# A change to a kernel

A Trainium2 kernel in raw Bass. Each change is traced through the code before it is run; then its result is given, and at the end why.

## The inputs

From the reference program:

~~~python
kernel_name = 'mk_xattn_seq_d2_seqx_r2_b4c051'
~~~

The reference program's inputs, by name, type and shape:

~~~text
x: float32 [4, 1024, 512]
ctx_1024: float32 [4, 64, 512]
L0_xattn_Wq_s: float32 [16, 512, 32]
L0_xattn_bq_s: float32 [16, 32]
L0_xattn_Wk_s: float32 [16, 512, 32]
L0_xattn_bk_s: float32 [16, 32]
L0_xattn_Wv_s: float32 [16, 512, 32]
L0_xattn_bv_s: float32 [16, 32]
L0_xattn_W1: float32 [512, 512]
L0_xattn_b1: float32 [512]
L0_xattn_g1: float32 [512]
L0_xattn_be1: float32 [512]
L0_xattn_Wq_c: float32 [16, 512, 32]
L0_xattn_bq_c: float32 [16, 32]
L0_xattn_Wk_c: float32 [16, 512, 32]
L0_xattn_bk_c: float32 [16, 32]
L0_xattn_Wv_c: float32 [16, 512, 32]
L0_xattn_bv_c: float32 [16, 32]
L0_xattn_W2: float32 [512, 512]
L0_xattn_b2: float32 [512]
L0_xattn_g2: float32 [512]
L0_xattn_be2: float32 [512]
L0_xattn_g3: float32 [512]
L0_xattn_be3: float32 [512]
L0_xattn_Wf1: float32 [512, 2048]
L0_xattn_bf1: float32 [2048]
L0_xattn_Wf2: float32 [2048, 512]
L0_xattn_bf2: float32 [512]
L1_xattn_Wt: float32 [512, 512]
L1_xattn_bt: float32 [512]
L1_xattn_Wv: float32 [512, 512]
L1_xattn_bv: float32 [512]
L1_xattn_Wg: float32 [512, 1024]
L1_xattn_bg: float32 [512]
L1_xattn_gamma: float32 [512]
L1_xattn_beta: float32 [512]
~~~

## The kernel

This version passes the check below. Parts that the changes do not touch are left out, as marked.

~~~python
import numpy as np
import concourse.bass as bass
from concourse import mybir
from contextlib import ExitStack
F32 = mybir.dt.float32
F32R = mybir.dt.float32r
BF16 = mybir.dt.bfloat16
ALU = mybir.AluOpType
ACT = mybir.ActivationFunctionType
AX = mybir.AxisListType.X
NB, T, C, H, DH = 4, 1024, 512, 16, 32
S = 64
KT = 4
EPS = 1e-5
SCALE = 1.0 / (DH ** -0.5)
NEG = -1e30
class Queue:
    def __init__(self, sem):
        self.sem, self.n, self.items, self.seen = sem, 0, [], {}
    def wait(self, *tokens):
        for t in tokens:
            if isinstance(t, list):
                self.wait(*t)
            elif t is not None and self.seen.get(id(t[0]), 0) < t[1]:
                self.seen[id(t[0])] = t[1]
                self.items.append((None, t[0], t[1]))
    def op(self, fn, *tokens, inc=True):
        self.wait(*tokens)
        if not inc:
            self.items.append((fn, None, 0))
            return None
        self.n += 1
        self.items.append((fn, self.sem, 1))
        return (self.sem, self.n)
    def dma(self, lane, out, in_, *tokens):
        self.wait(*tokens)
        lane[1] += 16
        self.items.append((lambda e, o=out, i=in_: e.dma_start(o, i), lane[0], 16))
        return (lane[0], lane[1])
    def last(self):
        return (self.sem, self.n)
    def play(self, eng):
        for fn, sem, n in self.items:
            if fn is None:
                eng.wait_ge(sem, n)
            elif sem is None:
                fn(eng)
            else:
                fn(eng).then_inc(sem, n)
class Banks:
    def __init__(self, aps, group=1):
        self.aps, self.free, self.at = aps, [[] for _ in aps], 0
    def take(self):
        i = self.at % len(self.aps)
        self.at += 1
        return i, self.aps[i], self.free[i]
def merge(a, b, ta, tb):
    done = [0.0, 0.0]
    live = [a, b]
    while live[0] or live[1]:
        i = 0 if live[1] is None or (live[0] is not None and done[0] / ta <= done[1] / tb) else 1
        cost = next(live[i], None)
        if cost is None:
            live[i] = None
        else:
            done[i] += cost
def window(gens, lag, width=2):
    live = []
    gens = list(gens)
    while gens or live:
        if gens and (not live or (len(live) < width and live[-1][1] >= lag)):
            live.append([gens.pop(0), 0])
        for g in list(live):
            g[1] += 1
            if next(g[0], StopIteration) is StopIteration:
                live.remove(g)
def program(nc, A, out):
    top = ExitStack()
    with top:
        sem = lambda n: top.enter_context(nc.semaphore(n))
        pe, act, dve, pool, sp = [Queue(sem(n)) for n in ("s_pe", "s_act", "s_dve", "s_pool", "s_sp")]
        engines = [pe, act, dve, pool]
        lanes = {}
        def lane(name):
            if name not in lanes:
                lanes[name] = [sem("d_" + name), 0]
            return lanes[name]
        def sb(ctx, name, shape, dt=F32):
            return ctx.enter_context(nc.sbuf_tensor(name, shape, dt))
        psum = top.enter_context(nc.psum_tensor("psum", [128, 8, 512], F32))
        bank = [psum[:, i, :] for i in range(8)]
        sa_d = nc.dram_tensor("sa_d", [C, NB * T], F32, kind="Internal").ap()
        x2_d = nc.dram_tensor("x2_d", [NB * T, C], F32, kind="Internal").ap()
        x3_d = nc.dram_tensor("x3_d", [NB * T, C], F32, kind="Internal").ap()
        wh_d = nc.dram_tensor("wh_d", [C, C], F32, kind="Internal").ap()
        wl_d = nc.dram_tensor("wl_d", [C, C], F32, kind="Internal").ap()
        vp_d = nc.dram_tensor("vp_d", [NB, C], F32, kind="Internal").ap()
        wvp_d = nc.dram_tensor("wvp_d", [NB, C], F32, kind="Internal").ap()
        u_d = nc.dram_tensor("u_d", [NB, C], F32, kind="Internal").ap()
        gb_d = nc.dram_tensor("gb_d", [1, C], F32, kind="Internal").ap()
        cb_d = nc.dram_tensor("cb_d", [NB, 1], F32, kind="Internal").ap()
# ... lines 102 to 104 left out
        ident = sb(top, "ident", [128, 128])
        identb = sb(top, "identb", [128, 128], BF16)
        mask_ts = sb(top, "mask_ts", [128, 128], BF16)
# ... lines 108 to 112 left out
        sm4 = sb(top, "sm4", [128, NB, 8])
        cb = sb(top, "cb", [128, NB])
        R = {}
        z = pool.op(lambda e: e.memset(ident[:], 0.0))
        t_ident = pool.op(lambda e: e.affine_select(out=ident[:], in_=ident[:], compare_op=ALU.not_equal, fill=1.0,
                                                    base=0, pattern=[[-1, 128]], channel_multiplier=1), z)
# ... lines 119 to 133 left out
        def col(name, k):
            return cols[:, col_at[name] + k:col_at[name] + k + 1]
        def fence():
            done = [q.last() for q in engines if q.n] + [(l[0], l[1]) for l in lanes.values()]
            for q in engines + [sp]:
                q.wait(done)
        def split_weight(src, raw, raw_free, hi, lo, ln):
            t = sp.dma(lane(ln), raw, src.rearrange("(k p) n -> p k n", p=128), raw_free)
            a = act.op(lambda e: e.activation(hi, raw, ACT.Copy), t)
            d = dve.op(lambda e: e.tensor_tensor(lo, raw, hi.bitcast(F32), ALU.subtract), t, a)
            return [a, d]
        def three(dst, lhs, rhs, start, stop, *tokens):
            pe.wait(*tokens)
            (lh, ll), (rh, rl) = lhs, rhs
            pe.op(lambda e: e.matmul(dst, lh, rh, start=start, stop=False), inc=False)
            pe.op(lambda e: e.matmul(dst, lh, rl, start=False, stop=False), inc=False)
            return pe.op(lambda e: e.matmul(dst, ll, rh, start=False, stop=stop), inc=stop)
        def layer_stats(xs, toks, sm):
            nt = len(xs)
            mv = sm[:, 64:64 + 2 * nt].rearrange("p (t a) -> p t a", a=2)
            st = sm[:, 0:6 * nt].rearrange("p (t a) -> p t a", a=6)
            ta = []
            for i, x in enumerate(xs):
                ta.append(dve.op(lambda e, i=i, x=x: e.bn_stats(st[:, i, :], x), toks[i]))
            tb = [dve.op(lambda e, i=i: e.bn_aggr(mv[:, i, :], st[:, i, :]), ta[i]) for i in range(nt)]
            v, r, u = (sm[:, 96 + 8 * j:96 + 8 * j + nt] for j in range(3))
            t = dve.op(lambda e: e.tensor_scalar(v, mv[:, :, 1], EPS, None, ALU.add), tb)
            t = act.op(lambda e: e.activation(u, v, ACT.Sqrt), t)
            t = dve.op(lambda e: e.reciprocal(r, u), t)
            t = dve.op(lambda e: e.tensor_tensor(u, r, r, ALU.mult), t)
            t = dve.op(lambda e: e.tensor_tensor(u, u, v, ALU.mult), t)
            t = dve.op(lambda e: e.tensor_scalar(u, u, -0.5, 1.5, ALU.mult, ALU.add), t)
            t = dve.op(lambda e: e.tensor_tensor(r, r, u, ALU.mult), t)
            return mv, r, t
        def normalise(xs, outs, toks, mv, r, t):
            got = []
            for i, (x, o) in enumerate(zip(xs, outs)):
                got.append(dve.op(lambda e, i=i, x=x, o=o: e.tensor_scalar(
                    o, x, mv[:, i, 0:1], r[:, i:i + 1], ALU.subtract, ALU.mult), t, toks[i]))
            return got
        def transposed(xs, toks, ring, ys, yfree, g, be, hi, lo, free):
            nt = len(xs)
            got, last = [], None
            for k in range(KT):
                b, ps, bfree = ring.take()
                for i, x in enumerate(xs):
                    t = pe.op(lambda e, i=i, x=x, ps=ps, k=k: e.transpose(
                        ps[:, 128 * i:128 * i + 128], x[:, 128 * k:128 * k + 128], ident[:]),
                        bfree, toks[i], t_ident, inc=i == nt - 1)
                last = t
                y = ys[k % 2][:, 0:128 * nt]
                t = act.op(lambda e, y=y, ps=ps, k=k: e.activation(
                    y, ps[:, 0:128 * nt], ACT.Identity, bias=col(be, k), scale=col(g, k)), t, yfree[k % 2], t_cols)
                ring.free[b] = [t]
                a = dve.op(lambda e, y=y, k=k: e.tensor_copy(hi[:, k, :], y), t, free)
                d = dve.op(lambda e, y=y, k=k: e.tensor_tensor(
                    lo[:, k, :], y, hi[:, k, :].bitcast(F32), ALU.subtract), a, t)
                yfree[k % 2] = [d]
                got.append(d)
                yield None
            yield got, last
# ... lines 195 to 216 left out
            def native(m, n, lhs, rhs, *tokens):
                b, ps, bfree = ring.take()
                for k in range(KT):
                    t = pe.op(lambda e, k=k, ps=ps: e.matmul(ps[0:m, 0:n], lhs(k), rhs(k), start=k == 0, stop=k == 3),
                              bfree, *tokens, inc=k == 3)
                return b, ps, t
# ... lines 223 to 256 left out
        def phase1(ctx):
            W = {}
            for nm in ("q", "k", "v"):
                W[nm] = (sb(ctx, f"w{nm}h", [128, KT, C], F32R), sb(ctx, f"w{nm}l", [128, KT, C], F32R))
            er = sb(ctx, "er", [128, 8, 512])
            xr = sb(ctx, "xr", [128, 2, 512])
            ys = [sb(ctx, f"y{i}", [128, 256]) for i in range(2)]
            xh = sb(ctx, "xh", [128, KT, T], F32R)
            xl = sb(ctx, "xl", [128, KT, T], F32R)
            v = sb(ctx, "v", [128, 8, C])
            stage = [sb(ctx, f"stage{i}", [128, T], F32R) for i in range(4)]
            qs = [sb(ctx, f"qs{p}", [128, 4, T], F32R) for p in range(2)]
            ks = [sb(ctx, f"ks{p}", [128, 4, T], F32R) for p in range(2)]
            esum = [[sb(ctx, f"es{o}{i}", [128, 512]) for i in range(4)] for o in range(2)]
            ssb = sb(ctx, "ssb", [128, 512])
            sao = sb(ctx, "sao", [128, 512])
            mx = sb(ctx, "mx", [128, 160])
            ones = sb(ctx, "ones", [128, 32])
            t_ones = dve.op(lambda e: e.memset(ones[:], 1.0))
            t_mx0 = pool.op(lambda e: e.memset(mx[:], 0.0))
            oh = esum[0][0][96:128, 0:512].rearrange("p (i n) -> p i n", i=4)
            t = pool.op(lambda e: e.memset(oh, 0.0), t_mx0)
            t = pool.op(lambda e: e.affine_select(out=oh, in_=oh, compare_op=ALU.not_equal, fill=1.0, base=0,
                                                  pattern=[[-1, 4], [0, 128]], channel_multiplier=1), t)
            pool.wait(t)
            t_oh = [dve.op(lambda e, p=p, q=q: e.tensor_copy(
                ks[p][96:128, :, 128 * q:128 * q + 128], oh), t) for p in range(2) for q in range(8)]
            tw, rf = {}, [[], []]
            for j, nm in enumerate(("q", "k", "v")):
                tw[nm] = split_weight(A[f"W{nm}_s"], er[:, 4 * (j % 2):4 * (j % 2) + 4, :], rf[j % 2],
                                      W[nm][0][:], W[nm][1][:], f"raw{j % 2}")
                rf[j % 2] = tw[nm]
            ringB = Banks(bank[0:4])
            ringS = Banks(bank[4:6])
            ringO = Banks(bank[6:8])
            xfree = [[], []]
            yfree = [[], []]
            xhfree, vfree, stfree = [], [], []
            stack_free = [[], []]
            efree = [list(rf[i // 4]) for i in range(8)]
            esfree = [[[t_oh] for _ in range(4)] for _ in range(2)]
            ssfree, saofree = [], []
            mxfree = [t_mx0]
            state = {"e": 0, "o": 0, "fin": None}
            def gen_ln(b):
                got = []
                for qt in range(4):
                    toks = [sp.dma(lane(f"x{i}"), xr[:, i, :],
                                   x_d[b * T + qt * 256 + i * 128:b * T + qt * 256 + (i + 1) * 128, :], xfree[i])
                            for i in range(2)]
                    xs = [xr[:, i, :] for i in range(2)]
                    mv, r, t = layer_stats(xs, toks, small[:, 0, :])
                    yield 0.1
                    tn = normalise(xs, xs, toks, mv, r, t)
                    yield 0.1
                    ts = slice(256 * qt, 256 * qt + 256)
                    for step in transposed(xs, tn, ringB, ys, yfree, "g1", "be1", xh[:, :, ts], xl[:, :, ts], xhfree):
                        if step is None:
                            yield 1
                        else:
                            got.append(step[0])
                            for i in range(2):
                                xfree[i] = [step[1]]
                state["xn", b] = got
            def gen_proj(g):
                b, gg = divmod(g, 4)
                got = {}
                for c2 in range(2):
                    for w, nm in enumerate(("q", "k")):
                        bk, ps, bfree = ringB.take()
                        cs = slice(128 * gg, 128 * gg + 128)
                        ts = slice(512 * c2, 512 * c2 + 512)
                        for k in range(KT):
                            t = three(ps, (W[nm][0][:, k, cs], W[nm][1][:, k, cs]), (xh[:, k, ts], xl[:, k, ts]),
                                      k == 0, k == KT - 1, bfree, tw[nm], state["xn", b][2 * c2][k],
                                      state["xn", b][2 * c2 + 1][k])
                            yield 3
                        hi, lo = stage[2 * w][:, ts], stage[2 * w + 1][:, ts]
                        bias = col(f"b{nm}_s", gg)
                        a = act.op(lambda e, hi=hi, ps=ps, bias=bias: e.activation(
                            hi, ps, ACT.Identity, bias=bias, scale=1.0), t, stfree, t_cols)
                        d = dve.op(lambda e, hi=hi, lo=lo, ps=ps, bias=bias: e.scalar_tensor_tensor(
                            lo, ps, bias, hi.bitcast(F32), ALU.add, ALU.subtract), a, stfree)
                        ringB.free[bk] = [a, d]
                        got[w, c2] = [a, d]
                state["stage", g] = got
                if gg == 3:
                    xhfree[:] = [t]
            def stack(g):
                par = g % 2
                tl = {}
                for c2 in range(2):
                    ts = slice(512 * c2, 512 * c2 + 512)
                    for w, order in ((0, (0, 1, 0)), (1, (0, 0, 1))):
                        for r, part in enumerate(order):
                            tl[w, c2] = sp.dma(lane(f"stk{par}{w}{c2}"),
                                               (qs, ks)[w][par][32 * r:32 * r + 32, :, ts].bitcast(F32),
                                               stage[2 * w + part][:, ts].bitcast(F32),
                                               state["stage", g][w, c2], stack_free[par])
                stfree[:] = list(tl.values())
                state["stack", g] = tl
            def gen_max(g):
                par = g % 2
                tl = state["stack", g]
                tm = []
                for ti in range(8):
                    wd = 128 * (ti + 1)
                    per = 4 if ti < 2 else 2 if ti < 4 else 1
                    need = [tl[0, 0], tl[1, 0]] + ([tl[0, 1], tl[1, 1]] if ti >= 4 else [])
                    for h0 in range(0, 4, per):
                        b0, _, f0 = ringB.take()
                        b1, _, f1 = ringB.take()
                        pair = psum[:, b0:b0 + 2, :].rearrange("p a n -> p (a n)")
                        stride = 128 if ti == 0 else 256 if ti == 1 else 512
                        for u in range(per):
                            i = h0 + u
                            q = qs[par][0:96, i, 128 * ti:128 * ti + 128]
                            for c0 in range(0, wd, 512):
                                w = min(512, wd - c0)
                                at = u * stride + c0
                                diag = c0 + w == wd
                                pe.op(lambda e, q=q, i=i, at=at, w=w, c0=c0, pair=pair, diag=diag: e.matmul(
                                    pair[:, at:at + w], q, ks[par][0:96, i, c0:c0 + w], start=True, stop=not diag),
                                    need, f0, f1, inc=False)
                                if diag:
                                    t = pe.op(lambda e, at=at, w=w, pair=pair: e.matmul(
                                        pair[:, at + w - 128:at + w], identb[:], mask_ts[:], start=False, stop=True),
                                        t_consts, inc=u == per - 1)
                        src = pair[:, 0:per * stride].rearrange("p (u n) -> p u n", u=per)[:, :, 0:wd] if per > 1 else pair[:, 0:wd]
                        at = 96 + 4 * ti + h0
                        d = dve.op(lambda e, at=at, per=per, src=src: e.tensor_reduce(
                            mx[:, at:at + per], src, AX, ALU.max, negate=True), t, mxfree)
                        ringB.free[b0] = [d]
                        ringB.free[b1] = [d]
                        tm.append(d)
                        yield per * (wd + 128) / 512
                b0, _, f0 = ringB.take()
                b1, _, f1 = ringB.take()
                for ti in range(8):
                    t = pe.op(lambda e, ti=ti, b0=b0: e.transpose(
                        bank[b0 + ti // 4][:, 128 * (ti % 4):128 * (ti % 4) + 128], mx[:, 4 * ti:4 * ti + 128], ident[:]),
                        tm, f0, f1, t_ident, inc=ti == 7)
                mxfree[:] = [t]
                pair = psum[96:128, b0:b0 + 2, :].rearrange("p a n -> p (a n)")
                tq = [act.op(lambda e, i=i, pair=pair: e.activation(qs[par][96:128, i, :], pair, ACT.Copy),
                             t, stack_free[par]) for i in range(4)]
                ringB.free[b0] = ringB.free[b1] = [tq[3]]
                state["max", g] = tq
                yield 4
            def gen_v(b):
                got = []
                for st in range(8):
                    bk, ps, bfree = ringS.take()
                    for k in range(KT):
                        ss = slice(128 * st, 128 * st + 128)
                        t = three(ps, (xh[:, k, ss], xl[:, k, ss]), (W["v"][0][:, k, :], W["v"][1][:, k, :]),
                                  k == 0, k == KT - 1, bfree, tw["v"], state["xn", b][st // 2][k])
                        yield 3
                    d = act.op(lambda e, ps=ps, st=st: e.activation(v[:, st, :], ps, ACT.Copy), t, vfree)
                    ringS.free[bk] = [d]
                    got.append(d)
                    if st == 3:
                        finish()
                state["v", b] = got
            def finish():
                if state["fin"] is None:
                    return
                g, c2, o, ob, po, tsum, tpv = state["fin"]
                state["fin"] = None
                b, gg = divmod(g, 4)
                sbk, ps, sfree = ringS.take()
                for i in range(4):
                    t = pe.op(lambda e, i=i, ps=ps: e.matmul(ps[32 * i:32 * i + 32, :], ones[:], esum[o][i][:],
                                                             start=True, stop=True), tsum[i], sfree, t_ones)
                    esfree[o][i] = [t]
                a = dve.op(lambda e, ps=ps: e.reciprocal(ssb[:], ps), t, ssfree)
                ringS.free[sbk] = [a]
                d = dve.op(lambda e, po=po: e.tensor_tensor(sao[:], po, ssb[:], ALU.mult), a, tpv, saofree)
                ssfree[:] = [d]
                ringO.free[ob] = [d]
                t0 = b * T + c2 * 512
                saofree[:] = [sp.dma(lane("sa"), sa_d[128 * gg:128 * gg + 128, t0:t0 + 512], sao[:], d)]
            def gen_a(g):
                b, gg = divmod(g, 4)
                par = g % 2
                if gg == 0:
                    yield from gen_v(b)
                tv = state["v", b]
                tl, tq = state["stack", g], state["max", g]
                for c2 in range(2):
                    o = state["o"] % 2
                    state["o"] += 1
                    ob, po, ofree = ringO.take()
                    nj = 4 * c2 + 4
                    tsum = [None] * 4
                    pending = []
                    def products(i, jj, off, dst, slot, x, po, nj, o):
                        t = pe.op(lambda e: e.matmul(
                            po[32 * i:32 * i + 32, off:512], v[:, jj, 128 * gg + 32 * i:128 * gg + 32 * i + 32],
                            dst[:, off:512], start=jj == 0, stop=jj == nj - 1), x, tv[jj], ofree)
                        if jj == 0:
                            tsum[i] = t
                        else:
                            tsum[i] = pool.op(lambda e: e.tensor_tensor(
                                esum[o][i][:, off:512], esum[o][i][:, off:512], dst[:, off:512], ALU.add), tsum[i], x)
                            efree[slot] = [tsum[i], t]
                        return t
                    for j in range(nj):
                        off = max(0, 128 * (j - 4 * c2))
                        for i in range(4):
                            sbk, ps, sfree = ringS.take()
                            t = pe.op(lambda e, i=i, j=j, ps=ps, off=off, c2=c2: e.matmul(
                                ps[:, off:512], ks[par][:, i, 128 * j:128 * j + 128],
                                qs[par][:, i, 512 * c2 + off:512 * c2 + 512], start=True, stop=j < 4 * c2),
                                sfree, [tl[0, c2], tl[1, 0]] + ([tl[1, 1]] if j >= 4 else []), tq[i], t_oh, inc=j < 4 * c2)
                            if j >= 4 * c2:
                                t = pe.op(lambda e, ps=ps, off=off: e.matmul(
                                    ps[:, off:off + 128], identb[:], mask_st[:], start=False, stop=True), t_consts)
                            if j == 0:
                                dst, free, slot = esum[o][i], esfree[o][i], None
                            else:
                                slot = state["e"] % 8
                                state["e"] += 1
                                dst, free = er[:, slot, :], efree[slot]
                            x = act.op(lambda e, dst=dst, ps=ps, off=off: e.activation(
                                dst[:, off:512], ps[:, off:512], ACT.Exp, scale=SCALE), t, free)
                            ringS.free[sbk] = [x]
                            pending.append((i, j, off, dst, slot, x))
                            yield 1.2 * (512 - off) / 512
                            if i == 3 and len(pending) > 4:
                                for _ in range(4):
                                    tpv = products(*pending.pop(0), po, nj, o)
                                yield 4 * (512 - off) / 512
                        if j == 2:
                            finish()
                    while pending:
                        tpv = products(*pending.pop(0), po, nj, o)
                    yield 1
                    state["fin"] = (g, c2, o, ob, po, tsum, tpv)
                stack_free[par][:] = [t]
                if gg == 3:
                    vfree[:] = [tpv]
            def chain(*gens):
                for x in gens:
                    yield from x
            for x in chain(gen_ln(0), gen_proj(0)):
                pass
            stack(0)
            for x in chain(gen_proj(1), gen_max(0)):
                pass
            for g in range(16):
                todo, total = [], 0
                if g < 15:
                    stack(g + 1)
                if g + 2 < 16:
                    if (g + 2) % 4 == 0:
                        todo.append(gen_ln((g + 2) // 4))
                        total += 17
                    todo.append(gen_proj(g + 2))
                    total += 48
                if g < 15:
                    todo.append(gen_max(g + 1))
                    total += 49
                merge(gen_a(g), chain(*todo), 88 + (96 if g % 4 == 0 else 0), max(total, 1))
            finish()
            fence()
        def phase2(ctx):
            W = {}
# ... lines 525 to 544 left out
            def weight(j, nm):
                tw[nm] = split_weight(A[nm], raws[j], rfree[j], W[nm][0][:], W[nm][1][:], f"raw{j}")
                rfree[j] = tw[nm]
            weight(0, "W1")
            weight(1, "Wq_c")
            t_b1 = sp.dma(lane("b1"), b1b[:], A["b1"].partition_broadcast(128))
            t_b2 = sp.dma(lane("b2"), b2b[:], A["b2"].partition_broadcast(128))
            nm_ = [sb(ctx, f"nm{p}", [128, 16]) for p in range(2)]
            sm_ = [sb(ctx, f"sm{p}", [128, 16]) for p in range(2)]
            ringI = Banks(bank[0:3])
            xfree = [[[] for _ in range(4)] for _ in range(3)]
            F = {"s": [], "a": [], "y": [[], []], "q": [[], []]}
            Q, X = {}, {}
            def chunk(c):
                p, b = c % 3, c // 2
                t0 = 512 * c
                xs = [xt[p][:, i, :] for i in range(4)]
                ts_ = sp.dma(lane("cs"), sx[:], sa_d[:, t0:t0 + 512].rearrange("(k p) n -> p k n", p=128), F["s"])
                tx = [sp.dma(lane(f"cx{p}{i}"), xs[i], x_d[t0 + 128 * i:t0 + 128 * i + 128, :], xfree[p][i]) for i in range(4)]
                yield 0.1
                tsp = []
                for k in range(KT):
                    a = act.op(lambda e, k=k: e.activation(ah[:, k, :], sx[:, k, :], ACT.Identity, bias=col("bv_s", k),
                                                           scale=1.0), ts_, F["a"])
                    tsp.append(dve.op(lambda e, k=k: e.scalar_tensor_tensor(
                        al[:, k, :], sx[:, k, :], col("bv_s", k), ah[:, k, :].bitcast(F32), ALU.add, ALU.subtract), a))
                tb = [pool.op(lambda e, i=i: e.tensor_tensor(xs[i], xs[i], b1b[:], ALU.add), tx[i], t_b1) for i in range(4)]
                yield 0.1
                t1 = []
                for i in range(4):
                    bk, ps, bfree = ringI.take()
                    r = slice(128 * i, 128 * i + 128)
                    for k in range(KT):
                        t = three(ps, (ah[:, k, r], al[:, k, r]), (W["W1"][0][:, k, :], W["W1"][1][:, k, :]),
                                  k == 0, k == 3, bfree, tsp[k], tw["W1"])
                        yield 3
                    d = dve.op(lambda e, i=i, ps=ps: e.tensor_tensor(xs[i], ps, xs[i], ALU.add), t, tb[i])
                    ringI.free[bk] = [d]
                    t1.append(d)
                ta = t
                mv, r_, tr = layer_stats(xs, t1, small[:, 0, :])
                yield 0.1
                xn = [sx[:, i, :] for i in range(4)]
                tn = normalise(xs, xn, t1, mv, r_, tr)
                X[c] = [pool.op(lambda e, i=i: e.tensor_tensor(xs[i], xs[i], b2b[:], ALU.add), tn[i], t_b2) for i in range(4)]
                yield 0.1
                for step in transposed(xn, tn, ringI, ys, F["y"], "g2", "be2", ah, al, [ta]):
                    if step is None:
                        yield 2
                    else:
                        txn, tl = step
                F["s"] = [tl]
                tq = []
                qp = c % 2
                for m in range(4):
                    bk, ps, bfree = ringI.take()
                    for k in range(KT):
                        t = three(ps, tuple(W["Wq_c"][j][:, k, 128 * m:128 * m + 128] for j in range(2)),
                                  (ah[:, k, :], al[:, k, :]), k == 0, k == 3, bfree, txn[k], tw["Wq_c"])
                        yield 3
                    a = act.op(lambda e, m=m, ps=ps: e.activation(qh[qp][:, m, :], ps, ACT.Identity, bias=col("bq_c", m),
                                                                  scale=1.0), t, F["q"][qp])
                    d = dve.op(lambda e, m=m, ps=ps: e.scalar_tensor_tensor(
                        ql[qp][:, m, :], ps, col("bq_c", m), qh[qp][:, m, :].bitcast(F32), ALU.add, ALU.subtract),
                        a, F["q"][qp])
                    ringI.free[bk] = [a, d]
                    tq.append(d)
                F["a"] = [t]
                Q[c] = tq
# ... lines 614 to 626 left out
            t_kv = []
            def context():
                for m in range(4):
                    b, ps, bfree = ringT.take()
                    for k in range(KT):
                        t = pe.op(lambda e, m=m, k=k, ps=ps: e.matmul(
                            ps[:, 0:256], wkv[0][:, k, 128 * m:128 * m + 128], ct[:, k, :], start=k == 0, stop=k == 3),
                            t_ct, t_wk, bfree, inc=k == 3)
                    for i in range(4):
                        r = slice(32 * i, 32 * i + 32)
                        src = ps[r, 0:256].rearrange("p (b s) -> p b s", s=S)
                        dh, dl = (q[r, :, m, 64 * i:64 * i + 64] for q in (kbh, kbl))
                        bias = cols[r, col_at["bk_c"] + m:col_at["bk_c"] + m + 1]
                        a = act.op(lambda e, dh=dh, src=src, bias=bias: e.activation(
                            dh, src, ACT.Identity, bias=bias, scale=1.0), t, tz, t_cols)
                        t_kv.append(dve.op(lambda e, dh=dh, dl=dl, src=src, bias=bias: e.scalar_tensor_tensor(
                            dl, src, bias, dh.bitcast(F32), ALU.add, ALU.subtract), a, tz))
                    ringT.free[b] = [a, t_kv[-1]]
                    yield 8
                t_wv = sp.dma(lane("wk"), wkv[0][:], A["Wv_c"].rearrange("(k p) n -> p k n", p=128), t)
                weight(0, "W2")
                for b in range(NB):
                    bk, ps, bfree = ringT.take()
                    for k in range(KT):
                        t = pe.op(lambda e, b=b, k=k, ps=ps: e.matmul(
                            ps, cd[k // 2][:, 512 * (k % 2) + 128 * b:512 * (k % 2) + 128 * b + 128], wkv[0][:, k, :],
                            start=k == 0, stop=k == 3), td, t_wv, bfree, inc=k == 3)
                    for j in range(2):
                        r = slice(64 * j, 64 * j + 64)
                        o, i0, i1 = (q.rearrange("p (h j d) -> p h j d", j=2, d=DH)[:, :, j, :]
                                     for q in (vb[r, b, :], ps[r, :], bvc[r, :]))
                        t_kv.append(dve.op(lambda e, o=o, i0=i0, i1=i1: e.tensor_tensor(o, i0, i1, ALU.add), t, tz, t_bvc))
                    ringT.free[bk] = [t_kv[-1]]
                    yield 16
                for i in range(2):
                    ppfree[i], pTfree[i] = [t], [t_kv[-1]]
                for i in range(4):
                    xfree[1][i] = rfree[0]
                    xfree[2][i] = rfree[1]
            ppfree, pTfree, cfree = [[], []], [[], []], [[], []]
            S_, P_, V_ = {}, {}, {}
# ... lines 668 to 686 left out
            def weights(n):
                p = n % 2
                t4 = dve.op(lambda e: e.tensor_reduce(sm_[p][:], pp[p][:], AX, ALU.add), S_[n])
                t5 = dve.op(lambda e: e.reciprocal(nm_[p][:], sm_[p][:]), t4)
                P_[n] = pool.op(lambda e: e.tensor_tensor(pp[p][:], pp[p][:], nm_[p][:].unsqueeze(2).broadcast_to((128, 16, S)),
                                                          ALU.mult), t5)
# ... lines 693 to 708 left out
            C_ = {}
# ... lines 710 to 724 left out
            def project(n):
# ... lines 726 to 736 left out
                xfree[px][i] = [sp.dma(lane(f"sx{px}{i}"), x2_d[128 * n:128 * n + 128, :], x, d)]
            def tiles(ns):
                for n in ns:
                    if n < 32:
                        yield from scores(n)
                    if 0 <= n - 3 < 32:
                        yield from project(n - 3)
                    if 0 <= n - 1 < 32:
                        yield from turn(n - 1)
                    if 0 <= n - 2 < 32:
                        yield from values(n - 2)
                    if n < 32:
                        weights(n)
                    yield 0.1
            merge(chunk(0), context(), 115, 96)
            for c in range(8):
                merge(tiles(range(4 * c, 4 * c + 4)), chunk(c + 1) if c < 7 else iter(()), 110, 115)
            for _ in tiles(range(32, 35)):
                pass
            fence()
        def phase3(ctx):
            f1h, f1l = (sb(ctx, f"f1{j}", [128, KT, 2048], F32R) for j in "hl")
            f2h, f2l = (sb(ctx, f"f2{j}", [128, 16, C], F32R) for j in "hl")
            xt = [sb(ctx, f"fx{p}", [128, 2, C]) for p in range(2)]
# ... lines 761 to 810 left out
            F = [{"x": [rf[p], rf[p]], "n": [rf[2 + p]], "a": [], "h": [[], []], "y": [[], []], "yb": []} for p in range(2)]
# ... lines 812 to 899 left out
        def phase4(ctx):
# ... lines 901 to 906 left out
            NX, NG = 16, 16
# ... lines 908 to 912 left out
            X = {}
            def load(n):
                X[n] = sp.dma(lane(f"g{n % NX}"), x3[n % NX][:], x3_d[128 * n:128 * n + 128, :], x3free[n % NX])
            for n in range(4):
# ... lines 917 to 986 left out
        def _(e):
            pe.play(e)
        @block.scalar
        def _(e):
            act.play(e)
        @block.vector
        def _(e):
            dve.play(e)
        @block.gpsimd
        def _(e):
            pool.play(e)
        @block.sync
        def _(e):
            sp.play(e)
def kernel(**inputs):
# ... lines 1002 to 1030 left out
    for n, a in lay.items():
        a = _np.ascontiguousarray(a)
        arrays[f"in_{n}"] = a
        aps[n] = nc.dram_tensor(f"in_{n}", a.shape, _mybir.dt.from_np(a.dtype), kind="ExternalInput").ap()
    out = nc.dram_tensor("out_0", (4, 1024, 512), _mybir.dt.float32, kind="ExternalOutput").ap()
# ... lines 1036 to 1039 left out
~~~

## The check

Each version is built for the chip and then run in the instruction-level simulator with its race detector on. The run must end, and the outputs must be finite and agree with the reference within bounds. A version can fail by a data race, a semaphore race, a deadlock, NaN or inf, wrong values, a read of memory that it has not written, or a refusal by the build. The simulator fills memory that was never written with NaN and refuses most reads of bytes that still belong to an earlier tile. The race detector takes semaphore waits and drains, with what follows from them, as order. Queue order serves between TensorE's matmuls and transposes, except in the row-tile case below; on another engine it does not order a compute instruction's write after an earlier compute instruction's read, whatever the distance. It also counts as data races, when nothing orders them, two engines on one PSUM bank and 32-partition quadrant, reads included; two matmuls from different row tiles of one tiling mode into one bank and quadrant; and two Pool instructions in which different Q7 cores both read or both write the same 16 partitions, the cores being counted from each operand's start partition. A wait on an engine's compute instruction covers its earlier compute instructions. Most reads of SBUF or PSUM bytes last written under another tensor's name are refused, padding included.

## Change 1, to the kernel above

~~~diff
--- before.py
+++ after.py
@@ -14,6 +14,11 @@
 EPS = 1e-5
 SCALE = 1.0 / (DH ** -0.5)
 NEG = -1e30
+LN_GAP = (10, 10, 6)
+MX_GAP = 2
+MAX_TOTAL = 65
+LATE = 2
+CH_GAP = (4, 10, 16, 6)
 class Queue:
     def __init__(self, sem):
         self.sem, self.n, self.items, self.seen = sem, 0, [], {}
@@ -54,16 +59,15 @@
         i = self.at % len(self.aps)
         self.at += 1
         return i, self.aps[i], self.free[i]
-def merge(a, b, ta, tb):
-    done = [0.0, 0.0]
-    live = [a, b]
-    while live[0] or live[1]:
-        i = 0 if live[1] is None or (live[0] is not None and done[0] / ta <= done[1] / tb) else 1
-        cost = next(live[i], None)
+def merge(*streams):
+    live = [[g, total, 0.0] for g, total in streams]
+    while live:
+        s = min(live, key=lambda s: s[2] / s[1])
+        cost = next(s[0], None)
         if cost is None:
-            live[i] = None
+            live.remove(s)
         else:
-            done[i] += cost
+            s[2] += cost
 def window(gens, lag, width=2):
     live = []
     gens = list(gens)
@@ -268,11 +272,10 @@
             qs = [sb(ctx, f"qs{p}", [128, 4, T], F32R) for p in range(2)]
             ks = [sb(ctx, f"ks{p}", [128, 4, T], F32R) for p in range(2)]
             esum = [[sb(ctx, f"es{o}{i}", [128, 512]) for i in range(4)] for o in range(2)]
-            ssb = sb(ctx, "ssb", [128, 512])
-            sao = sb(ctx, "sao", [128, 512])
-            mx = sb(ctx, "mx", [128, 160])
-            ones = sb(ctx, "ones", [128, 32])
-            t_ones = dve.op(lambda e: e.memset(ones[:], 1.0))
+            sao = [sb(ctx, f"sao{o}", [128, 512]) for o in range(2)]
+            mx = sb(ctx, "mx", [128, 176])
+            ones = sm4[:].rearrange("p b e -> p (b e)")
+            t_ones = dve.op(lambda e: e.memset(ones, 1.0))
             t_mx0 = pool.op(lambda e: e.memset(mx[:], 0.0))
             oh = esum[0][0][96:128, 0:512].rearrange("p (i n) -> p i n", i=4)
             t = pool.op(lambda e: e.memset(oh, 0.0), t_mx0)
@@ -286,29 +289,33 @@
                 tw[nm] = split_weight(A[f"W{nm}_s"], er[:, 4 * (j % 2):4 * (j % 2) + 4, :], rf[j % 2],
                                       W[nm][0][:], W[nm][1][:], f"raw{j % 2}")
                 rf[j % 2] = tw[nm]
-            ringB = Banks(bank[0:4])
-            ringS = Banks(bank[4:6])
-            ringO = Banks(bank[6:8])
+            ringB = Banks(bank[0:1])
+            ringM = Banks(bank[1:4])
+            ringS = Banks(bank[4:7])
+            ringO = Banks(bank[7:8])
             xfree = [[], []]
             yfree = [[], []]
             xhfree, vfree, stfree = [], [], []
             stack_free = [[], []]
             efree = [list(rf[i // 4]) for i in range(8)]
             esfree = [[[t_oh] for _ in range(4)] for _ in range(2)]
-            ssfree, saofree = [], []
+            saofree = [[], []]
             mxfree = [t_mx0]
             state = {"e": 0, "o": 0, "fin": None}
             def gen_ln(b):
                 got = []
-                for qt in range(4):
-                    toks = [sp.dma(lane(f"x{i}"), xr[:, i, :],
+                def load(qt):
+                    return [sp.dma(lane(f"x{i}"), xr[:, i, :],
                                    x_d[b * T + qt * 256 + i * 128:b * T + qt * 256 + (i + 1) * 128, :], xfree[i])
                             for i in range(2)]
+                toks = load(0)
+                for qt in range(4):
+                    yield LN_GAP[0]
                     xs = [xr[:, i, :] for i in range(2)]
                     mv, r, t = layer_stats(xs, toks, small[:, 0, :])
-                    yield 0.1
+                    yield LN_GAP[1]
                     tn = normalise(xs, xs, toks, mv, r, t)
-                    yield 0.1
+                    yield LN_GAP[2]
                     ts = slice(256 * qt, 256 * qt + 256)
                     for step in transposed(xs, tn, ringB, ys, yfree, "g1", "be1", xh[:, :, ts], xl[:, :, ts], xhfree):
                         if step is None:
@@ -317,6 +324,8 @@
                             got.append(step[0])
                             for i in range(2):
                                 xfree[i] = [step[1]]
+                    if qt < 3:
+                        toks = load(qt + 1)
                 state["xn", b] = got
             def gen_proj(g):
                 b, gg = divmod(g, 4)
@@ -335,6 +344,7 @@
                         bias = col(f"b{nm}_s", gg)
                         a = act.op(lambda e, hi=hi, ps=ps, bias=bias: e.activation(
                             hi, ps, ACT.Identity, bias=bias, scale=1.0), t, stfree, t_cols)
+                        yield LATE
                         d = dve.op(lambda e, hi=hi, lo=lo, ps=ps, bias=bias: e.scalar_tensor_tensor(
                             lo, ps, bias, hi.bitcast(F32), ALU.add, ALU.subtract), a, stfree)
                         ringB.free[bk] = [a, d]
@@ -359,50 +369,49 @@
                 par = g % 2
                 tl = state["stack", g]
                 tm = []
+                yield 8
                 for ti in range(8):
                     wd = 128 * (ti + 1)
-                    per = 4 if ti < 2 else 2 if ti < 4 else 1
-                    need = [tl[0, 0], tl[1, 0]] + ([tl[0, 1], tl[1, 1]] if ti >= 4 else [])
+                    per = 4 if ti == 0 else 2 if ti == 1 else 1
                     for h0 in range(0, 4, per):
-                        b0, _, f0 = ringB.take()
-                        b1, _, f1 = ringB.take()
-                        pair = psum[:, b0:b0 + 2, :].rearrange("p a n -> p (a n)")
-                        stride = 128 if ti == 0 else 256 if ti == 1 else 512
-                        for u in range(per):
-                            i = h0 + u
-                            q = qs[par][0:96, i, 128 * ti:128 * ti + 128]
-                            for c0 in range(0, wd, 512):
-                                w = min(512, wd - c0)
-                                at = u * stride + c0
-                                diag = c0 + w == wd
-                                pe.op(lambda e, q=q, i=i, at=at, w=w, c0=c0, pair=pair, diag=diag: e.matmul(
-                                    pair[:, at:at + w], q, ks[par][0:96, i, c0:c0 + w], start=True, stop=not diag),
-                                    need, f0, f1, inc=False)
+                        for c0 in range(0, wd, 512):
+                            w = min(512, wd - c0)
+                            diag = c0 + w == wd
+                            bk, ps, bfree = ringM.take()
+                            for u in range(per):
+                                i = h0 + u
+                                q = qs[par][0:96, i, 128 * ti:128 * ti + 128]
+                                t = pe.op(lambda e, q=q, i=i, u=u, w=w, c0=c0, ps=ps, diag=diag: e.matmul(
+                                    ps[:, u * w:u * w + w], q, ks[par][0:96, i, c0:c0 + w], start=True, stop=not diag),
+                                    [tl[0, ti // 4], tl[1, c0 // 512]], bfree, inc=not diag)
                                 if diag:
-                                    t = pe.op(lambda e, at=at, w=w, pair=pair: e.matmul(
-                                        pair[:, at + w - 128:at + w], identb[:], mask_ts[:], start=False, stop=True),
+                                    t = pe.op(lambda e, u=u, w=w, ps=ps: e.matmul(
+                                        ps[:, u * w + w - 128:u * w + w], identb[:], mask_ts[:], start=False, stop=True),
                                         t_consts, inc=u == per - 1)
-                        src = pair[:, 0:per * stride].rearrange("p (u n) -> p u n", u=per)[:, :, 0:wd] if per > 1 else pair[:, 0:wd]
-                        at = 96 + 4 * ti + h0
-                        d = dve.op(lambda e, at=at, per=per, src=src: e.tensor_reduce(
-                            mx[:, at:at + per], src, AX, ALU.max, negate=True), t, mxfree)
-                        ringB.free[b0] = [d]
-                        ringB.free[b1] = [d]
-                        tm.append(d)
-                        yield per * (wd + 128) / 512
-                b0, _, f0 = ringB.take()
-                b1, _, f1 = ringB.take()
-                for ti in range(8):
-                    t = pe.op(lambda e, ti=ti, b0=b0: e.transpose(
-                        bank[b0 + ti // 4][:, 128 * (ti % 4):128 * (ti % 4) + 128], mx[:, 4 * ti:4 * ti + 128], ident[:]),
-                        tm, f0, f1, t_ident, inc=ti == 7)
+                            src = ps[:, 0:per * w].rearrange("p (u n) -> p u n", u=per)
+                            at = 4 * ti + h0 + (96 if diag else 160 - 16)
+                            d = dve.op(lambda e, at=at, per=per, src=src: e.tensor_reduce(
+                                mx[:, at:at + per], src, AX, ALU.max, negate=True), t, mxfree)
+                            ringM.free[bk] = [d]
+                            tm.append(d)
+                            yield per * (w + 128 * diag) / 512
+                tm = [dve.op(lambda e: e.tensor_tensor(mx[:, 112:128], mx[:, 112:128], mx[:, 160:176], ALU.min), tm)]
+                yield MX_GAP
+                tq = []
+                for c2 in range(2):
+                    bk, ps, bfree = ringM.take()
+                    for ti in range(4 * c2, 4 * c2 + 4):
+                        t = pe.op(lambda e, ti=ti, ps=ps: e.transpose(
+                            ps[:, 128 * (ti % 4):128 * (ti % 4) + 128], mx[:, 4 * ti:4 * ti + 128], ident[:]),
+                            tm, bfree, t_ident, inc=ti % 4 == 3)
+                    tc = [act.op(lambda e, i=i, ps=ps, c2=c2: e.activation(
+                        qs[par][96:128, i, 512 * c2:512 * c2 + 512], ps[96:128, :], ACT.Copy),
+                        t, stack_free[par]) for i in range(4)]
+                    ringM.free[bk] = [tc[3]]
+                    tq.append(tc)
+                    yield 2
                 mxfree[:] = [t]
-                pair = psum[96:128, b0:b0 + 2, :].rearrange("p a n -> p (a n)")
-                tq = [act.op(lambda e, i=i, pair=pair: e.activation(qs[par][96:128, i, :], pair, ACT.Copy),
-                             t, stack_free[par]) for i in range(4)]
-                ringB.free[b0] = ringB.free[b1] = [tq[3]]
                 state["max", g] = tq
-                yield 4
             def gen_v(b):
                 got = []
                 for st in range(8):
@@ -416,26 +425,35 @@
                     ringS.free[bk] = [d]
                     got.append(d)
                     if st == 3:
-                        finish()
+                        for _ in finish():
+                            pass
                 state["v", b] = got
             def finish():
                 if state["fin"] is None:
                     return
-                g, c2, o, ob, po, tsum, tpv = state["fin"]
+                g, c2, o, t_o, tsum = state["fin"]
                 state["fin"] = None
                 b, gg = divmod(g, 4)
                 sbk, ps, sfree = ringS.take()
                 for i in range(4):
-                    t = pe.op(lambda e, i=i, ps=ps: e.matmul(ps[32 * i:32 * i + 32, :], ones[:], esum[o][i][:],
+                    t = pe.op(lambda e, i=i, ps=ps: e.matmul(ps[32 * i:32 * i + 32, :], ones, esum[o][i][:],
                                                              start=True, stop=True), tsum[i], sfree, t_ones)
                     esfree[o][i] = [t]
-                a = dve.op(lambda e, ps=ps: e.reciprocal(ssb[:], ps), t, ssfree)
+                ssb = esum[o][0]
+                a = act.op(lambda e, ps=ps: e.activation(ssb[:], ps, ACT.Copy), t)
                 ringS.free[sbk] = [a]
-                d = dve.op(lambda e, po=po: e.tensor_tensor(sao[:], po, ssb[:], ALU.mult), a, tpv, saofree)
-                ssfree[:] = [d]
-                ringO.free[ob] = [d]
+                yield
+                td = []
+                for q in range(4):
+                    r = slice(128 * q, 128 * q + 128)
+                    d = dve.op(lambda e, r=r: e.reciprocal(ssb[:, r], ssb[:, r]), a)
+                    td.append(dve.op(lambda e, r=r: e.tensor_tensor(sao[o][:, r], sao[o][:, r], ssb[:, r], ALU.mult), d, t_o))
+                    if q < 3:
+                        yield
+                esfree[o][0] = [td[-1]]
                 t0 = b * T + c2 * 512
-                saofree[:] = [sp.dma(lane("sa"), sa_d[128 * gg:128 * gg + 128, t0:t0 + 512], sao[:], d)]
+                saofree[o][:] = [sp.dma(lane(f"sa{o}"), sa_d[128 * gg:128 * gg + 128, t0:t0 + 512], sao[o][:], td)]
+                yield
             def gen_a(g):
                 b, gg = divmod(g, 4)
                 par = g % 2
@@ -450,6 +468,7 @@
                     nj = 4 * c2 + 4
                     tsum = [None] * 4
                     pending = []
+                    fin = finish()
                     def products(i, jj, off, dst, slot, x, po, nj, o):
                         t = pe.op(lambda e: e.matmul(
                             po[32 * i:32 * i + 32, off:512], v[:, jj, 128 * gg + 32 * i:128 * gg + 32 * i + 32],
@@ -468,7 +487,7 @@
                             t = pe.op(lambda e, i=i, j=j, ps=ps, off=off, c2=c2: e.matmul(
                                 ps[:, off:512], ks[par][:, i, 128 * j:128 * j + 128],
                                 qs[par][:, i, 512 * c2 + off:512 * c2 + 512], start=True, stop=j < 4 * c2),
-                                sfree, [tl[0, c2], tl[1, 0]] + ([tl[1, 1]] if j >= 4 else []), tq[i], t_oh, inc=j < 4 * c2)
+                                sfree, [tl[0, c2], tl[1, 0]] + ([tl[1, 1]] if j >= 4 else []), tq[c2][i], t_oh, inc=j < 4 * c2)
                             if j >= 4 * c2:
                                 t = pe.op(lambda e, ps=ps, off=off: e.matmul(
                                     ps[:, off:off + 128], identb[:], mask_st[:], start=False, stop=True), t_consts)
@@ -483,16 +502,18 @@
                             ringS.free[sbk] = [x]
                             pending.append((i, j, off, dst, slot, x))
                             yield 1.2 * (512 - off) / 512
+                            if j >= 2:
+                                next(fin, None)
                             if i == 3 and len(pending) > 4:
                                 for _ in range(4):
                                     tpv = products(*pending.pop(0), po, nj, o)
                                 yield 4 * (512 - off) / 512
-                        if j == 2:
-                            finish()
                     while pending:
                         tpv = products(*pending.pop(0), po, nj, o)
                     yield 1
-                    state["fin"] = (g, c2, o, ob, po, tsum, tpv)
+                    t_o = act.op(lambda e, po=po, o=o: e.activation(sao[o][:], po, ACT.Copy), tpv, saofree[o])
+                    ringO.free[ob] = [t_o]
+                    state["fin"] = (g, c2, o, t_o, tsum)
                 stack_free[par][:] = [t]
                 if gg == 3:
                     vfree[:] = [tpv]
@@ -505,20 +526,18 @@
             for x in chain(gen_proj(1), gen_max(0)):
                 pass
             for g in range(16):
-                todo, total = [], 0
+                todo = [(gen_a(g), 88 + (96 if g % 4 == 0 else 0))]
                 if g < 15:
                     stack(g + 1)
+                    todo.append((gen_max(g + 1), MAX_TOTAL))
                 if g + 2 < 16:
                     if (g + 2) % 4 == 0:
-                        todo.append(gen_ln((g + 2) // 4))
-                        total += 17
-                    todo.append(gen_proj(g + 2))
-                    total += 48
-                if g < 15:
-                    todo.append(gen_max(g + 1))
-                    total += 49
-                merge(gen_a(g), chain(*todo), 88 + (96 if g % 4 == 0 else 0), max(total, 1))
-            finish()
+                        todo.append((chain(gen_ln((g + 2) // 4), gen_proj(g + 2)), 64 + 4 * sum(LN_GAP) + 4 * LATE))
+                    else:
+                        todo.append((gen_proj(g + 2), 48 + 4 * LATE))
+                merge(*todo)
+            for _ in finish():
+                pass
             fence()
         def phase2(ctx):
             W = {}
@@ -561,7 +580,7 @@
                 xs = [xt[p][:, i, :] for i in range(4)]
                 ts_ = sp.dma(lane("cs"), sx[:], sa_d[:, t0:t0 + 512].rearrange("(k p) n -> p k n", p=128), F["s"])
                 tx = [sp.dma(lane(f"cx{p}{i}"), xs[i], x_d[t0 + 128 * i:t0 + 128 * i + 128, :], xfree[p][i]) for i in range(4)]
-                yield 0.1
+                yield CH_GAP[0]
                 tsp = []
                 for k in range(KT):
                     a = act.op(lambda e, k=k: e.activation(ah[:, k, :], sx[:, k, :], ACT.Identity, bias=col("bv_s", k),
@@ -569,7 +588,7 @@
                     tsp.append(dve.op(lambda e, k=k: e.scalar_tensor_tensor(
                         al[:, k, :], sx[:, k, :], col("bv_s", k), ah[:, k, :].bitcast(F32), ALU.add, ALU.subtract), a))
                 tb = [pool.op(lambda e, i=i: e.tensor_tensor(xs[i], xs[i], b1b[:], ALU.add), tx[i], t_b1) for i in range(4)]
-                yield 0.1
+                yield CH_GAP[1]
                 t1 = []
                 for i in range(4):
                     bk, ps, bfree = ringI.take()
@@ -583,11 +602,11 @@
                     t1.append(d)
                 ta = t
                 mv, r_, tr = layer_stats(xs, t1, small[:, 0, :])
-                yield 0.1
+                yield CH_GAP[2]
                 xn = [sx[:, i, :] for i in range(4)]
                 tn = normalise(xs, xn, t1, mv, r_, tr)
                 X[c] = [pool.op(lambda e, i=i: e.tensor_tensor(xs[i], xs[i], b2b[:], ALU.add), tn[i], t_b2) for i in range(4)]
-                yield 0.1
+                yield CH_GAP[3]
                 for step in transposed(xn, tn, ringI, ys, F["y"], "g2", "be2", ah, al, [ta]):
                     if step is None:
                         yield 2
@@ -748,9 +767,9 @@
                     if n < 32:
                         weights(n)
                     yield 0.1
-            merge(chunk(0), context(), 115, 96)
+            merge((chunk(0), 115), (context(), 96))
             for c in range(8):
-                merge(tiles(range(4 * c, 4 * c + 4)), chunk(c + 1) if c < 7 else iter(()), 110, 115)
+                merge((tiles(range(4 * c, 4 * c + 4)), 110), (chunk(c + 1) if c < 7 else iter(()), 115 + sum(CH_GAP)))
             for _ in tiles(range(32, 35)):
                 pass
             fence()
~~~

### Trace

1. The diff in order:
 - Constants `LN_GAP`, `MX_GAP`, `MAX_TOTAL`, `LATE`, `CH_GAP`: emission weights.
 - `merge` takes any number of (stream, total) pairs.
 - `ssb` goes; `sao` becomes two tiles; `mx` goes from 160 to 176 columns; `ones` becomes a view of `sm4`.
 - Rings: B = bank 0, M = banks 1-3, S = banks 4-6, O = bank 7.
 - `gen_ln` loads `xr` one yield (`LN_GAP[0]`) ahead of its statistics in emission; `gen_proj` yields between `a` and `d`.
 - `gen_max` works one bank at a time, with partial maxima in 160:176 and two transposed halves.
 - `finish` is a generator: ACT copies the sums into `esum[o][0]`, DVE works in quarters, lanes are `sa0` and `sa1`.
 - `gen_a` waits `tq[c2][i]`, steps `fin` from j=2, and copies `po` to `sao[o]` on ACT.
 - The main loop merges three streams; phase 2 changes yields and `merge` calls.

2. `merge`: can a stream be dropped early? A None cost removes a stream. `gen_a`, `gen_v`, `gen_ln`, `gen_proj`, `gen_max` and `chunk` yield numbers. `finish` yields None but is only stepped by `next(fin, None)` or a for loop. `live.remove(s)` finds the same list. An empty `iter(())` is removed at once.

3. Deadlock: every token comes from an op already emitted, and each queue plays in emission order. Emission order is thus an order in which every wait can be met. No cycle can form unless a wait is on a count never incremented. `inc=False` ops return None, which `wait` skips.

4. Space: `ssb` + `sao` was 4096 bytes per partition, the two `sao` are 4096. `mx` goes 640 to 704, `ones` gives back its 128. Net growth is not positive.

5. `sm4` is [128, 4, 8], so the view is [128, 32] fp32, the old shape of `ones`. It is memset on DVE before use, and the finish matmuls wait `t_ones`. The tensor name is the same for write and read. Whether phase 0 leaves something in `sm4` for later is in lines left out; nothing printed shows it.

6. Can a ring bank be taken again before its `free` is renewed?
 - Ring B is used by `gen_ln` and `gen_proj`, which are chained. `gen_proj` yields inside, including at `LATE`, but no other stream takes ring B. `ringB.free[bk] = [a, d]` precedes its next take.
 - Ring M is used only by `gen_max`; each take and free have no yield between.
 - Ring S is used by `gen_v`, `gen_a` and `finish`, one stream. `gen_v` calls `finish` after setting its own free; `gen_a` steps it after `ringS.free[sbk] = [x]`; `finish` sets free before its first yield.
 - Ring O: taken at the start of a half, freed with `[t_o]` at its end; the first product waits `ofree`.
 So one bank never has two owners, and PE waits the reader each time. In bank 0 DVE's read waits `a`, so ACT and DVE do not overlap.

7. `gen_max` indices.
 - ti=0: per 4, w 128, columns 0:512 of one bank, outputs 96..99.
 - ti=1: per 2, w 256, h0 = 0 and 2, outputs 100..103.
 - ti=3: w 512, 0+512 equals wd, so diag, outputs 108..111.
 - ti=4: c0=0 is not diag, at = 16+h0+144 = 160+h0; c0=512, w 128, is diag, at = 112+h0.
 - ti=7: partial 172..175, diag 124..127 with w 512.
 Each diag group is finished before the next `start=True` in that bank. That start clears bits, not data, by the Trainium skill's PSUM page, so earlier heads stay. For a non-diag matmul `inc=True` gives `t`; for diag the last u gives it. The reduce source [128, 1, w] gives [128, 1], matching the output.

8. Combining: values are negated maxima, so min of 112:128 and 160:176 is the negated maximum over both key blocks. It waits all `tm`. Transposes read at most columns 28:156; columns 128:155 still hold the memset zeros, and 160 on is not read. Rows 100..127 of the transposed data meet zero rows of `oh` in `ks`. Values agree with the old version.

9. Is `mx` overwritten too early? Next round's reduces wait `mxfree = [t]`, the last transpose, which waited the min. The initial value is `t_mx0`.

10. Stack waits: Q tile ti needs half ti//4, keys c0 need half c0//512. Both are waited, and a lane's last token counts all three DMAs. The ACT copies write `qs[96:128, i, 512*c2:...]` after `stack_free[par]`; `gen_a` half c2 reads just those columns plus `tq[c2][i]`. Stacking g+2 waits the last QK of `gen_a(g)`, later on PE than all of `gen_max(g)`.

11. `finish`: state is read at the first `next`, at j=2, when it holds the previous half. Half c2=0 gives 2*4 = 8 calls; the generator needs six at most. The final one and the one in `gen_v` are run to the end. After `gen_v`, `fin` returns at once.

12. `esum[o][0]` as `ssb`: is any reader left? The copy waits `t`, the fourth sum matmul. PE had waited each `tsum[i]` from Pool, and the jj=0 PV matmul precedes on PE. The earlier Exp write is ordered through those. Reciprocal waits `a`, multiply waits `d` and `t_o`. `esfree[o][0] = [td[-1]]` guards the next Exp, two halves on; heads 1-3 wait PE's `t`. Quarters are disjoint.

13. `sao[o]`: ACT writes after `tpv` and `saofree[o]`. DVE multiplies in place, the DMA waits all `td`, and the next ACT write waits that DMA. Consecutive halves alternate o, and the finish for the same o is fully emitted before it. The lane has one DMA in flight, so its waits are unambiguous.

14. `gen_ln`: `load(qt+1)` comes after `xfree[i] = [step[1]]`, the last transpose, which waited normalise. The next `bn_stats` waits the DMA, which also orders its writes to `small` after the old normalise reads. `xhfree` comes from `gen_proj(4b+3)`, later on PE than `gen_v(b)`.

15. New overlap of `gen_max(g+1)` with `gen_proj(g+2)` and `gen_ln`: `mx`, `qs`, `ks`, ring M against `stage`, `xr`, `xh`, `small`, ring B. Nothing is shared. `stfree` changes only in `stack`, before the merge; `d` after `LATE` still waits `a` and `stfree`.

16. Phase 2: only emission points move. `chunk(c+1)` takes `xfree[(c+1)%3]`, set by tiles up to 4(c-2)+3, projected at 4c-2, before that merge. `X[c]` and `Q[c]` exist before tiles of c. `context` still completes before `chunk(1)`. `scores`, `turn` and `values` are partly left out and unchanged.

17. Weighing: no fault is found. The riskiest new access is ACT's overwrite of `esum[o][0]`, closed by waiting `t` and by `esfree[o][0] = [td[-1]]`. The residual risk is `sm4` in the unseen lines. The forecast is a pass.

Verdict before the run: it passes the check (chance of passing: 88 in 100).

### Result

The version passed the check.

## Why change 1 passed

A near version failed with a data race:

~~~text
PsumBankConflict: PSUM bank conflict (core 0): Activation READ(psum) and the earlier PE WRITE(psum) both use PSUM bank 0, partitions 0-31, and nothing orders them: the earlier instruction is PE instruction #99 and engine Activation is only synchronized with PE instructions through #96.
Prior Instruction I-196 :  PE Matmult out=[dt.float32@psum_set:[[4096, 128], [1, 512]]] in=[dt.float32r@xh_set:[[4096, 128], [1, 512]], dt.float32r@wkl_set:[[2048, 128], [1, 128]]] start_tensor_calc=False stop_tensor_calc=False tile_size=(128, 128) tile_position=(0, 0) 
[cut]
~~~

From that version to this one (the hunks that bear on the fault; 6 others are left out):

~~~diff
--- before.py
+++ after.py
@@ -330,5 +331,4 @@
                 b, gg = divmod(g, 4)
                 got = {}
-                late = None
                 for c2 in range(2):
                     for w, nm in enumerate(("q", "k")):
@@ -341,18 +341,13 @@
                                       state["xn", b][2 * c2 + 1][k])
                             yield 3
-                            if late:
-                                late()
-                                late = None
                         hi, lo = stage[2 * w][:, ts], stage[2 * w + 1][:, ts]
                         bias = col(f"b{nm}_s", gg)
                         a = act.op(lambda e, hi=hi, ps=ps, bias=bias: e.activation(
                             hi, ps, ACT.Identity, bias=bias, scale=1.0), t, stfree, t_cols)
-                        def late(hi=hi, lo=lo, ps=ps, bias=bias, a=a, bk=bk, at=(w, c2)):
-                            d = dve.op(lambda e: e.scalar_tensor_tensor(
-                                lo, ps, bias, hi.bitcast(F32), ALU.add, ALU.subtract), a, stfree)
-                            ringB.free[bk] = [a, d]
-                            got[at] = [a, d]
-                yield LATE
-                late()
+                        yield LATE
+                        d = dve.op(lambda e, hi=hi, lo=lo, ps=ps, bias=bias: e.scalar_tensor_tensor(
+                            lo, ps, bias, hi.bitcast(F32), ALU.add, ALU.subtract), a, stfree)
+                        ringB.free[bk] = [a, d]
+                        got[w, c2] = [a, d]
                 state["stage", g] = got
                 if gg == 3:
@@ -421,5 +416,5 @@
                 got = []
                 for st in range(8):
-                    bk, ps, bfree = ringB.take()
+                    bk, ps, bfree = ringS.take()
                     for k in range(KT):
                         ss = slice(128 * st, 128 * st + 128)
@@ -428,5 +423,5 @@
                         yield 3
                     d = act.op(lambda e, ps=ps, st=st: e.activation(v[:, st, :], ps, ACT.Copy), t, vfree)
-                    ringB.free[bk] = [d]
+                    ringS.free[bk] = [d]
                     got.append(d)
                     if st == 3:
~~~

The easiest place to break is PSUM bank 0, now the only bank of `ringB = Banks(bank[0:1])`. `take()` returns the free list as it stands, so the previous owner's readers must be in that list before the next take.

In this version `ringB.free[bk] = [a, d]` runs after `yield LATE` but before the next `ringB.take()`. Both users of ring B, `gen_ln` and `gen_proj`, run in one chained stream, and `gen_v` takes from `ringS`. PE therefore waits for both readers.

The near version put that line inside `late()`, called, for every group of a `gen_proj` but its last, only after the next group's first `three` and its `yield 3`. That group had already taken bank 0 with the stale list. The message fits: Activation is synchronized through PE #96, and the unordered write is #99, three matmuls later. Its operands `xh` and `wkl`, with start and stop both False, match the third matmul of a first `three` for K. The Activation read is then likely the preceding Q group's `a`.

The near version also had `gen_v` take from `ringB`, in a stream merged with `gen_proj`, with yields between take and free. That is a second route to a stale list (not run).

The deciding rule is the checker's: two engines on one bank and quadrant must be ordered. The Trainium skill's PSUM page states the same hazard for the chip.

The trace in hindsight. The forecast was right. Step 6 decided it: it asked whether a bank can be retaken before its `free` is renewed, and answered that for each ring, including across the yield at `LATE`. Step 15 supports it for the merged streams. Recounted: eight calls of `fin` in the short half against six needed; partial maxima in 160 to 175; the last transpose reads 28:156. Step 5 left open whether unseen lines keep something in `sm4`; the pass settles that for the checked outputs. Step 16 rested on unchanged lines that are partly left out. The pass settles nothing about the chip.

To carry over. When a ring shrinks to one bank and yields are added between a take and its reads, check that every reader's token is in the ring's free list before the next take, and that no other interleaved stream takes from that ring meanwhile.
